# A change to a kernel

A Trainium2 kernel in Tile. Each change is traced through the code before it is run; then its result is given, and at the end why.

## The inputs

From the reference program:

~~~python
kernel_name = 'mk_conv_seq_d1_conv_nchw512_10f044'
def setup_inputs(seed: int = 0):
    np.random.seed(seed)
    _w = jnp.asarray
    def _rec_inputs():
        import jax
        import jax.numpy as jnp
        _gk = jax.random.key(seed)
        x = 7.22e-05 + 1 * jax.random.normal(jax.random.fold_in(_gk, 1), (16, 512, 32, 32), jnp.float32)
        return x
    x = _rec_inputs()
    def _L0_conv_setup():
        import jax, jax.numpy as jnp
        import numpy as np
        NUM_HEADS = 4
        NUM_GROUPS = 8
        EPS = 1e-05
        key = jax.random.key(seed)
        ks = jax.random.split(key, 4)
        b, c, h, w = (16, 512, 32, 32)
        x = jax.random.normal(ks[0], (b, c, h, w), dtype=jnp.float32)
        norm_gamma = jnp.ones((c,), dtype=jnp.float32)
        norm_beta = jnp.zeros((c,), dtype=jnp.float32)
        qkv_w = jax.random.normal(ks[1], (3 * c, c), dtype=jnp.float32) * c ** (-0.5)
        qkv_b = jnp.zeros((3 * c,), dtype=jnp.float32)
        proj_w = jax.random.normal(ks[2], (c, c), dtype=jnp.float32) * c ** (-0.5)
        proj_b = jnp.zeros((c,), dtype=jnp.float32)
        return {'x': x, 'norm_gamma': norm_gamma, 'norm_beta': norm_beta, 'qkv_w': qkv_w, 'qkv_b': qkv_b, 'proj_w': proj_w, 'proj_b': proj_b}
    _L0_conv_all = _L0_conv_setup()
    _L0_conv_in = {k: v for k, v in _L0_conv_all.items() if k in ('norm_gamma', 'norm_beta', 'qkv_w', 'qkv_b', 'proj_w', 'proj_b', )}
    del _L0_conv_all
    return {
        "x": x,
        "L0_conv_norm_gamma": _L0_conv_in["norm_gamma"],
        "L0_conv_norm_beta": _L0_conv_in["norm_beta"],
        "L0_conv_qkv_w": _L0_conv_in["qkv_w"],
        "L0_conv_qkv_b": _L0_conv_in["qkv_b"],
        "L0_conv_proj_w": _L0_conv_in["proj_w"],
        "L0_conv_proj_b": _L0_conv_in["proj_b"],
    }
~~~

## The kernel

This version passes the check below. Parts that the changes do not touch are left out, as marked.

~~~python
import math
from contextlib import ExitStack, nullcontext
import concourse.bass as bass
import concourse.tile as tile
from concourse import mybir
from concourse.bass import ds, ts
from concourse.masks import make_identity
from concourse._compat import with_exitstack
F32 = mybir.dt.float32
I32 = mybir.dt.int32
AF = mybir.ActivationFunctionType
ALU = mybir.AluOpType
AX = mybir.AxisListType
P = 128
HEADS = 4
GROUPS = 8
EPS = 1e-5
BLK = 32
HALF = 512
LIMIT = 1e20
URGENT = 40
class Norm:
    def __init__(self, nc, gn, ps, avg, neghalf, gamma, beta, ncc, n, tags=("acc", "acc")):
# ... lines 24 to 26 left out
        self.pin = lambda ins: ins
    def chunk(self, mv, x, c):
        for step in self.chunk_steps(mv, x, c):
            step()
# ... lines 31 to 38 left out
    def group(self, mv, first=0):
        for step in self.group_steps(mv, first):
            step()
        return self.result
    def group_steps(self, mv, first=0, sign=1.0):
# ... lines 44 to 52 left out
        def scale():
            ins = nc.vector.tensor_mul(tile_("sc"), t["rstd"], self.gamma[:, first : first + k])
            self.result = t["mu"], t["sc"]
            return ins
        return [
            lambda: nc.tensor.matmul(bank("pm"), self.avg, mv[:, :, 0], start=True, stop=True),
            lambda: nc.vector.tensor_sub(tile_("d"), mv[:, :, 0], t["pm"]),
            lambda: nc.vector.tensor_mul(tile_("d2"), t["d"], t["d"]),
            lambda: nc.vector.tensor_add(tile_("vv"), t["d2"], mv[:, :, 1]),
            lambda: nc.vector.tensor_scalar_mul(tile_("mu"), t["pm"], sign),
            lambda: nc.tensor.matmul(bank("pv"), self.avg, t["vv"], start=True, stop=True),
            lambda: nc.vector.tensor_scalar_add(tile_("ve"), t["pv"], EPS),
            lambda: nc.gpsimd.tensor_tensor(
                tile_("rstd"), t["ve"], self.neghalf[:, :k], ALU.pow
            ),
            scale,
        ]
    def shift(self, mu, sc, first=0):
        nc, k = self.nc, mu.shape[1]
        t = self.gn.tile([P, k], F32, tag="t", name="t")
        self.pin(nc.vector.tensor_mul(t, mu, sc))
        sh = self.gn.tile([P, k], F32, tag="sh", name="sh")
        self.pin(nc.vector.tensor_sub(sh, self.beta[:, first : first + k], t))
        return sh
    def apply(self, xn, x, sc, sh, c, on_scalar):
        i = slice(c, c + 1)
        if on_scalar:
            return self.nc.scalar.activation(
                xn, x, AF.Identity, bias=sh[:, i], scale=sc[:, i]
            )
        return self.nc.vector.tensor_scalar(xn, x, sc[:, i], sh[:, i], ALU.mult, ALU.add)
# ... lines 84 to 96 left out
):
    nc = tc.nc
    B, C, N = x.shape
    NCC = C // P
    NH2 = N // HALF
    NB = N // P
    GC = C // GROUPS
    SCALE = 1.0 / math.sqrt(C // HEADS)
    assert C // HEADS == P and P % GC == 0 and GC % 32 == 0 and NCC == 4 and NH2 == 2
    dims = (B, C, N, NCC, NH2, NB, GC, SCALE)
# ... lines 107 to 133 left out
KC = 2
# ... lines 135 to 184 left out
def fast_path(ctx, tc, x, sources, out, consts, flag, dims):
    nc = tc.nc
    B, C, N, NCC, NH2, NB, GC, SCALE = dims
# ... lines 188 to 201 left out
    lpool = ctx.enter_context(tc.tile_pool(name="l", bufs=1))
    upool = ctx.enter_context(tc.tile_pool(name="u", bufs=2))
    ypool = ctx.enter_context(tc.tile_pool(name="y", bufs=2))
    gn = ctx.enter_context(tc.tile_pool(name="gn", bufs=2))
    dpool = ctx.enter_context(tc.tile_pool(name="rows", bufs=4, space=DRAM))
    kept = ctx.enter_context(tc.tile_pool(name="kept", bufs=1, space=DRAM))
    ps_s = ctx.enter_context(tc.tile_pool(name="ps_s", bufs=2, space=PSUM))
    ps_o = ctx.enter_context(tc.tile_pool(name="ps_o", bufs=1, space=PSUM))
    ps_a = ctx.enter_context(tc.tile_pool(name="ps_a", bufs=2, space=PSUM))
    opening_banks = ExitStack()
    banks = {"first": opening_banks.enter_context(
        tc.tile_pool(name="ps_y", bufs=2, space=PSUM)
    )}
    def other_banks():
        opening_banks.close()
        banks["own"] = ctx.enter_context(tc.tile_pool(name="ps_z", bufs=1, space=PSUM))
    spans = one.tile([BLK, B * HEADS], F32, name="spans")
    ones = one.tile([BLK, 1], F32, name="ones")
    table = one.tile([P, 2, BLK], F32, name="table")
    xs, xb, vs, qs, ks, os_, ob = {}, {}, {}, {}, {}, {}, {}
    mvs, scaled, xw, qw = {}, {}, {}, {}
    old = min(OLD, B)
    every_x = xpool.tile([P, NCC * N], F32, tag="x", name="x")
    def load_x(b, chunks=range(NCC)):
        for c in chunks:
# ... lines 227 to 235 stand in the diff
    home = {
        h: tpool.tile([P, 4, HALF], F32, tag=f"home{h}", name=f"home_{h}") for h in "AB"
    }
    load_x(0)
    primer = one.tile([BLK, 1], F32, name="primer")
    nc.gpsimd.memset(ones, 1.0)
    nc.scalar.activation(primer, ones, AF.Exp)
    nc.vector.memset(avg, 0.0)
    for g in range(P // GC):
        nc.vector.memset(avg[ts(g, GC), ts(g, GC)], 1.0 / GC)
    nc.vector.memset(neghalf, -0.5)
    eps = one.tile([P, 1], F32, name="eps")
    nc.vector.memset(eps, EPS)
    nc.gpsimd.memset(table, 0.0)
    for t, src in ((gamma_sb, gamma), (beta_sb, beta)):
        nc.gpsimd.dma_start(t, src)
    norm = Norm(nc, gn, ps_o, avg, neghalf, gamma_sb, beta_sb, NCC, N, ("o0", "o1"))
    def stats_steps(b, c):
        mean, spread_ = table[:, 0, c : c + 1], table[:, 1, c : c + 1]
        t = {}
        def first():
# ... lines 257 to 266 left out
            nc.scalar.activation(t["junk"], xs[b, c], AF.Identity, accum_out=sums[:, 0:1])
            nc.scalar.mul(mean, sums[:, 0:1], 1.0 / N)
            nc.scalar.mul(sums[:, 1:2], sums[:, 0:1], -1.0 / N)
        def second():
            sums = t["sums"]
            nc.scalar.activation(
                t["junk"], xs[b, c], AF.Square, bias=sums[:, 1:2], accum_out=spread_
            )
        return first, second
    def stats_chunk(b, c):
        run(stats_steps(b, c))
    def stats_group(b):
# ... lines 279 to 282 left out
        def gather():
            t["all"] = lpool.tile([P, N], F32, tag="tt", name=f"groups_{b}")
            rows = t["all"][:, : 6 * BLK].rearrange("p (s j) -> p s j", s=3)
            both = t["both"] = t["all"][:, 6 * BLK : 6 * BLK + 2]
            ve = t["all"][:, 6 * BLK + 2 : 6 * BLK + 3]
# ... lines 288 to 291 left out
            v.bn_aggr(both, rows.rearrange("p s j -> p j s"))
            v.tensor_scalar_add(ve, both[:, 1:2], EPS)
            nc.gpsimd.tensor_tensor(both[:, 1:2], ve, neghalf[:, 0:1], ALU.pow)
        def scale():
            back = t["all"][:, 8 * BLK : 10 * BLK].rearrange("p (s j) -> p s j", s=2)
            v.transpose(back, t["both"].unsqueeze(2).to_broadcast([P, 2, BLK]))
            sc = gn.tile([P, NCC], F32, tag="sc", name="sc")
            v.tensor_mul(sc, back[:, 1, k], gamma_sb)
            sh = norm.shift(back[:, 0, k], sc)
            for c in range(NCC):
                scaled[b, c] = sc, sh, c
        def part(n, step):
            with tc.issue_after(added[b - 1, 1, n].ins), tc.high_priority(2 * URGENT):
                step()
        first, second = (2, 3) if b == 1 else (3, 4) if b <= old else (2, 2)
        return [lambda: part(first, gather), lambda: part(second, scale)]
    def normalise(b, c, half, on_scalar=True):
        t = xs[b, c][:, ts(half, HALF)]
        sc, sh, i = scaled[b, c]
        return norm.apply(t, t, sc, sh, i, on_scalar)
# ... lines 312 to 359 left out
        to = dst.rearrange("p (r k) d -> p r k d", k=KC)
# ... lines 361 to 435 left out
    def keep_factors(site, groups, t, sums, eng):
# ... lines 437 to 443 left out
        for g, have in groups:
# ... lines 445 to 447 left out
            for c in range(2):
                eng.dma_start(store[site, g, c][:, o, 0:2, :], t[:, i, :, c, :])
            eng.dma_start(store[site, g, 0][:, o, 2, :], s1[:, i])
            eng.dma_start(store[site, g, 0][:, o, 3, :], s2[:, i])
            eng.dma_start(store[site, g, 1][:, o, 2, :], s4[:, i])
    wv, beside, between = {}, {}, {}
    def stage_v():
# ... lines 455 to 463 left out
        for n in ("a11", "a21", "a22", "a12"):
            r, kk = int(n[1]) - 1, int(n[2]) - 1
            for k in range(KC):
                nc.sync.dma_start(
                    wv[n][:, k, :], qkv_wT[ts(KC * kk + k, P), ds(base + r * HC, HC)]
                )
    def keep_kept(site, part, eng):
        if site == "v":
            t = rpool.tile([P, 4, HALF], F32, tag=f"r{part}", name=f"kv_tt_{part}")
            tt = t[:, :2].rearrange("p s (f d) -> p s f d", d=P)
            beside["s4"] = t[:, 2].rearrange("p (f d) -> p f d", d=P)
        else:
            tt = lpool.tile([P, 2, 4, P], F32, tag="tt", name=f"kproj_tt_{part}")
        if part == 0 and site == "proj":
            beside["s4"] = beside["spare"].rearrange("p (f d) -> p f d", d=P)
        if part == 0:
            keep_factors(
                site, ((0, (0, 1)), (1, (0, 1))),
                beside["v"].rearrange("p f (k c d) -> p f k c d", k=KC, c=2),
                (tt[:, 0], tt[:, 1], beside["s4"]), eng,
            )
            return
        for i, (n, g, o) in enumerate((("s3", 2, 0), ("a22", 2, 1), ("s4", 3, 0))):
            one = slice(i, i + 1)
            keep_factors(
                site, ((g, (o,)),),
                wv[n].rearrange("p k (c d) -> p k c d", c=2).unsqueeze(1),
                (tt[:, 0, one], tt[:, 1, one], beside["s4"][:, one]), eng,
# ... lines 492 to 501 left out
    def run(units):
        for u in units:
            u()
    def strassen(name, mm, out_, width=HALF, upper_first=False, copy=None, seeded=False):
# ... lines 506 to 514 left out
        def kept_copy(n):
# ... lines 516 to 518 left out
            with tc.high_priority(URGENT):
# ... lines 520 to 522 left out
        def p1():
# ... lines 524 to 529 left out
            with tc.high_priority(URGENT):
# ... lines 531 to 556 left out
        units = {1: p1, 2: p2, 3: p3, 4: p4, 5: p5, 6: p6, 7: p7}
        return [units[i] for i in ((1, 5, 2, 6, 7, 4, 3) if upper_first else ORDER)]
    results_of = {}
    shift = {"now": 0, "next": 0}
    def two_levels(name, site, b, blocks, finish, sums="make", homes="BBBB", prepare=None):
# ... lines 562 to 564 left out
        def placed():
            return tc.high_priority(URGENT) if opening else nullcontext()
        def part(g, i, row=None):
# ... lines 568 to 590 left out
        def make_sum(g, m):
# ... lines 592 to 597 left out
            with ExitStack() as order:
                if sums == "keep" and g == 0 and m in ("t1", "t2"):
                    order.enter_context(tc.issue_after(added[b - 1, 1, NB - 1].ins))
                    order.enter_context(tc.high_priority(URGENT))
# ... lines 602 to 613 left out
        def group_units(g):
# ... lines 615 to 629 left out
            def mm(acc, j, first):
# ... lines 631 to 633 left out
                with tc.issue_after(latest["product"].ins) if last else nullcontext():
                    for i in range(n):
                        latest["product"] = nc.tensor.matmul(
# ... lines 637 to 639 left out
            def out_(which, a, c=None):
# ... lines 641 to 648 left out
                else:
                    if g == 0:
                        turns = b < old and (b > 0 or site not in range(PAIRS))
                        turns = turns and (site != "proj" or b + 1 < old)
                        shift["now"] = shift["next"] if turns else 0
                        shift["next"] = (shift["next"] + turns) % 3
                    R[g] = rpool.tile(
                        [P, 2, 2, HALF], F32, tag=f"r{(g - shift['now']) % 3}",
# ... lines 657 to 663 left out
                with (
                    tc.high_priority(2 * URGENT if first else URGENT),
# ... lines 666 to 671 left out
            def empty(dst, src, row):
# ... lines 673 to 679 left out
                for i, f in enumerate(group):
# ... lines 681 to 684 left out
                    nc.scalar.activation(
                        dst[:, i, :], src[:, i, :], AF.Identity,
                        bias=projb_sb[:, o : o + 1],
# ... lines 688 to 692 left out
            def unit(*steps):
                def one():
                    for f in steps:
# ... lines 696 to 701 left out
            def end():
                combine(g)
                if g == len(OUTER) - 1:
                    with placed():
                        run(pending)
# ... lines 707 to 732 left out
        def add(o, i, j, row=None):
            def one():
                latest["added"] = nc.vector.tensor_add(
                    part(*o, row), part(*i, row), part(*j, row)
                )
            pending.append(one)
        def done(which, i, j):
            if prepare:
                pending.append(lambda: finish(which, part(*i), None))
                pending.append(lambda: finish(which, None, part(*j)))
                return
            pending.extend(
                lambda r=r: finish(which, r, part(*i, r), part(*j, r)) for r in range(2)
            )
        def combine(g):
            if g == 1 and opening:
                pending.append(lambda: result("c11", 0))
                add((1, 1), (0, 0), (1, 1), 0)
                add((1, 0), (1, 1), (0, 1), 0)
                def lower():
                    with tc.issue_after(latest["outer"].ins):
                        result("c11", 1)
                        nc.vector.tensor_add(part(1, 1, 1), part(0, 0, 1), part(1, 1, 1))
                pending.extend((lambda: None, lower))
            elif g == 1:
                if site == "v":
                    add((1, 1), (0, 0), (1, 1))
                done("c11", (0, 0), (1, 0))
                if site != "v":
                    add((1, 1), (0, 0), (1, 1))
                add((1, 0), (1, 1), (0, 1))
            elif g == 2 and opening:
                add((2, 0), (1, 1), (2, 0), 0)
            elif g == 2:
                add((2, 0), (1, 1), (2, 0))
                done("c22", (2, 0), (0, 1))
                done("c21", (2, 0), (2, 1))
                if prepare:
                    pending.append(lambda: finish("c12", part(1, 0), None))
            elif g == 3 and opening:
                def rest():
                    result("c12", 0)
                    beside["scores"] = latest["result"]
                    with tc.issue_after(latest["result"].ins):
                        for o, i, j in (((1, 0), (1, 1), (0, 1)), ((2, 0), (1, 1), (2, 0))):
                            nc.vector.tensor_add(part(*o, 1), part(*i, 1), part(*j, 1))
# ... lines 779 to 786 left out
            elif g == 3 and prepare:
                pending.append(lambda: finish("c12", None, part(3, 0)))
# ... lines 789 to 793 left out
        def result(which, r):
# ... lines 795 to 798 left out
            latest["result"] = finish(which, r, part(*i, r), part(*j, r))
# ... lines 800 to 812 left out
    def qk_groups(b, pair):
        def finish(which, r, a, c):
# ... lines 815 to 818 left out
            return nc.vector.scalar_tensor_tensor(
                st[b, h][:, ts(half, HALF)], a, qkb_sb[:, i : i + 1], c, ALU.add, ALU.add
# ... lines 821 to 826 left out
    def v_units(b, jj):
        def mm(acc, i, first):
            wi, bn = wv[FACTORS[i][0]], FACTORS[i][1]
            for k in range(KC):
                for g in range(2):
# ... lines 832 to 838 left out
                    run(between.pop((jj, i, 2 * k + g), ()))
# ... lines 840 to 852 left out
    def v_groups(b):
        rows = {}
        def finish(which, h, a, c):
            pair, half = int(which[1]) - 1, int(which[2]) - 1
            if h == 0:
                rows["to"] = ypool.tile(
                    [P, KC, HALF], F32, tag="y", name=f"vt_{b}_{pair}_{half}"
                )
            t = c if which == "c22" else a
            i = 2 * pair + h
            nc.vector.scalar_tensor_tensor(t, a, vb_sb[:, i : i + 1], c, ALU.add, ALU.add)
# ... lines 864 to 867 left out
        to = u.rearrange("p (q i j) -> p j q i", q=n, i=BLK)
# ... lines 869 to 878 left out
    def read_v(b, pair, half, rows):
        n = P // BLK
        if (b, pair) not in vs:
            vs[b, pair] = vpool.tile(
                [P, NH2, 2, P, NB // NH2], F32, tag="v", name=f"v_{b}_{pair}"
# ... lines 884 to 891 left out
    def wide_x(b, r, n):
        return xw[b][:, ts(r, KC * N)].rearrange("p (k n) -> p k n", k=KC)[
            :, :, ds(S3[n], W3)
        ]
    def thirds(b):
# ... lines 897 to 904 left out
        def parts(G):
# ... lines 906 to 908 left out
        def block(G, i, r, ch):
            f = THIRDS[G % count][i]
            if f in RAW_B:
                return xw[b][:, ds(raw_at(f, r, ch), H3)]
# ... lines 913 to 916 left out
        def all_blocks(G, r, ch):
            group = THIRDS[G % count]
            if group[0] in RAW_B:
# ... lines 920 to 923 left out
                return xw[b][:, ds(begin, 2 * d)].rearrange(
                    "p (i q) -> p i q", q=d
                )[:, :, ds(first_ - begin, H3)]
            return forms[G][:, r, : size(G), ts(ch, H3)]
        def make_forms(G):
            p, g = parts(G)
# ... lines 930 to 935 left out
            for i, (f, op, a, c) in enumerate(FORMS_B[g]):
                made[f] = forms[G][:, :, i, :]
                eng = nc.vector
                (eng.tensor_add if op == "+" else eng.tensor_sub)(made[f], of(a), of(c))
# ... lines 940 to 947 left out
        def make_sum(G, m):
            p, g = parts(G)
# ... lines 950 to 961 left out
            with ExitStack() as order:
                if G == 0 and m in ("t1", "t2"):
                    order.enter_context(tc.issue_after(added[b - 1, 1, NB - 1].ins))
                    order.enter_context(tc.high_priority(URGENT))
# ... lines 966 to 979 left out
        def load_weights(G, t):
            p, g = parts(G)
# ... lines 982 to 987 left out
        def sum_weights(G):
            p, g = parts(G)
            if raw(G):
                w = [wts[G, t] for t in range(2)]
                with tc.issue_after(late["third"].ins), tc.high_priority(URGENT):
                    inner_weights(w, size(G), ("s1",))
        def more_weights(G):
            if raw(G):
                w = [wts[G, t] for t in range(2)]
                with tc.high_priority(URGENT):
                    behind(added[max(added)], lambda: inner_weights(w, size(G), ("s3",)))
        def keep_weights(G, t):
            p, g = parts(G)
            if raw(G) and not (first and G in SECOND):
                nc.sync.dma_start(store3[p, g, t], wts[G, t][:, : size(G)])
        def evict(dst, src, row, G):
            p, g = parts(G)
# ... lines 1005 to 1012 left out
            for i, f in enumerate(group):
# ... lines 1014 to 1016 left out
                nc.scalar.activation(
                    dst[:, i, :], src[:, i, :], AF.Identity, bias=column(BIASED[f], p, row)
# ... lines 1019 to 1032 left out
        def group_units(G):
# ... lines 1034 to 1043 left out
                    latest["product"] = nc.tensor.matmul(
                        acc[:, ts(i, H3)], wts[G, t][:, i, slot, :], moving,
                        start=(start and i == 0), stop=True, skip_group_check=True,
                    )
            def out_(which, a, c=None):
# ... lines 1049 to 1056 left out
                step = slots[-1] - slots[0] if n > 1 else 1
# ... lines 1058 to 1099 left out
            def unit(k):
                def one():
# ... lines 1102 to 1107 left out
                    if waiting and late["heads"]:
                        run(waiting)
# ... lines 1110 to 1115 left out
        def turn_part(p, h, part):
            half, q = divmod(part, 2)
# ... lines 1118 to 1123 left out
            to = u[:, h].rearrange("p (q i j) -> p j q i", q=n, i=BLK)[:, ds(2 * q, 2)]
            of = made["vt"][:, h, ts(part, Q)].rearrange("p (j q i) -> p j q i", q=n, i=BLK)
# ... lines 1126 to 1139 left out
        def combine(G):
            p, g = parts(G)
# ... lines 1142 to 1144 left out
            def op(add, o, i, j, frees=()):
                def one():
                    a, c = at(i), at(j)
                    (nc.vector.tensor_add if add else nc.vector.tensor_sub)(at(o), a, c)
                    free(*frees)
                pending.append((G, one))
            def final(m, n, add, i, j, frees=()):
                def qk():
                    head_tiles(b, p)
                    dst = qw[b, p][m // 2][:, :, ds(S3[n], W3)]
                    (nc.vector.tensor_add if add else nc.vector.tensor_sub)(dst, at(i), at(j))
# ... lines 1156 to 1161 left out
                def v():
                    if "vt" not in made:
                        made["vt"] = vpool.tile([P, KC, N], F32, tag="v", name=f"vt_{b}")
                    (nc.vector.tensor_add if add else nc.vector.tensor_sub)(
                        made["vt"][:, :, ds(S3[n], W3)], at(i), at(j)
# ... lines 1167 to 1169 left out
            def alone(m, n, i, scale):
                def one():
                    head_tiles(b, p)
                    for row in range(2):
                        dst = qw[b, p][m // 2][:, row, ds(S3[n], W3)]
                        nc.scalar.activation(
                            dst, at(i, row), AF.Identity,
                            bias=column("k-v" if m else "q+v", p, row), scale=scale,
# ... lines 1178 to 1184 left out
            def turn(*parts_):
                for h in range(2):
                    for part in parts_:
                        pending.append((G, lambda h=h, part=part: turn_part(p, h, part)))
# ... lines 1189 to 1258 left out
    def form_steps(p, c):
        made = {}
        def load():
            for m, base in enumerate((0, 2 * C, C)):
                nc.sync.dma_start(
                    builder["tiles"][m // 2][:, ds(2 * (m % 2), 2)],
                    qkv_wT[:, ds(base + p * Q + c * P, P)].rearrange(
# ... lines 1266 to 1273 left out
        def add(first, last):
            def of(what):
                return quads(2 * what[0] + what[1]) if isinstance(what, tuple) else made[what]
            for f, op, a, e in FORMS_A[first:last]:
                eng = nc.vector
                made[f] = slot(f)
                made["last"] = (eng.tensor_add if op == "+" else eng.tensor_sub)(
                    made[f], of(a), of(e)
                )
        def send(first, last):
            t = builder["tiles"]
            for i, n, src in (
                (0, 4, t[2]), (4, 2, t[1][:, 2:4]), (6, 1, t[0][:, ds(OVER[6], 1)]),
                (7, 1, t[0][:, ds(OVER[14], 1)]), (8, 3, spare),
            ):
                if first <= i < last:
                    nc.sync.dma_start(forms_kept[p, c][:, ds(i, n)], src)
        def send_raw():
            for f, n in ((9, 2), (4, 1), (5, 1)):
                m, k = RAW_A[f]
                t = builder["tiles"][(2 * m + k) // 4]
                nc.sync.dma_start(
                    forms_kept[p, c][:, ds(kept_a.index(f), n)],
                    t[:, ds((2 * m + k) % 4, n)],
# ... lines 1298 to 1301 left out
        return (
            load, lambda: behind(added[max(added)], lambda: add(0, 3)),
            lambda: behind(added[max(added)], lambda: add(3, 6)),
            first_sends,
            lambda: behind(added[max(added)], lambda: add(6, 9)),
            lambda: behind(added[max(added)], lambda: add(9, 11)), lambda: send(6, 11),
        )
    def load_quads(p, g, c, w, eng):
        at = [kept_a.index(f) for f in THIRDS[g]]
        if len(at) == 2 and at[1] == at[0] + 1:
            eng.dma_start(w[:, :, 0:2, :], forms_kept[p, c][:, ds(at[0], 2)])
            return
        for i, k in enumerate(at):
            eng.dma_start(w[:, i, 0:2, :], forms_kept[p, c][:, k])
# ... lines 1316 to 1346 left out
    def lay_builder():
        def at(head, half, step):
            s, h = divmod(half + 16 * head, 2)
            extras.setdefault((s, h), []).append(step)
# ... lines 1351 to 1356 left out
        for head, tasks in BUILD:
            for what, half, *pace in tasks:
                if what == "clear":
                    at(head, half, builder.clear)
                elif what == "forms":
                    steps = form_steps(*chunks.pop(0))
                    for i, step in zip(FORM_STEPS[pace[0]], steps):
                        at(head, half + i, step)
# ... lines 1365 to 1374 left out
    def v_block(b, h, j):
        v, n = vs[b, h // 2], NB // NH2
        return v[:, h % 2, j, :] if b == 0 else v[:, j // n, h % 2, :, j % n]
    def proj_groups(b):
# ... lines 1379 to 1384 left out
        def prepare(which):
# ... lines 1386 to 1389 left out
            eng = nc.sync if own else nc.gpsimd
            dma = eng.dma_start(t, place(which)(x))
# ... lines 1392 to 1411 left out
    steps = B * HEADS * NB
# ... lines 1413 to 1421 left out
    def score(s, half):
        b, h, j = where(s)
        sc = ps_s.tile([P, HALF], F32, tag="s", name=f"s_{s}_{half}")
        with tc.issue_after(latest["product"].ins) if s + half == 0 else nullcontext():
# ... lines 1426 to 1430 left out
        with tc.high_priority(URGENT):
            exps[s] = nc.scalar.activation(ps[s][:, ts(half, HALF)], sc, AF.Exp, scale=SCALE)
        if not (h == 1 and j == 6 and 0 < b < B - 1):
            running_sum(s, half)
    def running_sum(s, half):
        b, h, j = where(s)
        by_half = b == B - 1
        i = ts(half, HALF) if by_half else ds(0, N)
# ... lines 1439 to 1448 left out
    def denominators(b, h):
# ... lines 1450 to 1454 left out
        part = lpool.tile([P, N // BLK], F32, tag="part", name=f"part_{b}_{h}")
        nc.vector.tensor_reduce(part, tt, AX.X, ALU.add)
        l = lpool.tile([BLK, 4, BLK], F32, tag="l", name=f"l_{b}_{h}")
        nc.vector.tensor_add(l[:, 0, :], part[ts(0, BLK), :], part[ts(1, BLK), :])
        nc.vector.tensor_add(l[:, 1, :], part[ts(2, BLK), :], part[ts(3, BLK), :])
# ... lines 1460 to 1483 left out
    def spread_inverse(b, h, step):
        if step == 0:
# ... lines 1486 to 1492 left out
    def last_division(b, h):
# ... lines 1494 to 1496 left out
        for half in range(NH2):
# ... lines 1498 to 1521 left out
    def divide(b, h):
        r = rinv.pop((b, h))
        for i in (ts(0, HALF), ts(1, HALF)) if b == B - 1 else (ds(0, N),):
            nc.vector.tensor_mul(os_[b, h][:, i], os_[b, h][:, i], r[:, i])
    def bias_of_v(b, h):
        nc.scalar.activation(os_[b, h], os_[b, h], AF.Identity, bias=vb_sb[:, h : h + 1])
    def spread(plan, units, first, last):
        for i, u in enumerate(units):
            plan[first + i * (last - first) // len(units)].append(u)
# ... lines 1531 to 1536 left out
    def products(plan, units, last, sizes=None):
        spread(plan, [None] * len(units), 0, last or NB)
        sizes = SIZES[sizes or last]
        assert sum(sizes) == len(units)
        for n in sizes:
            halfway.append(units[:n])
            units = units[n:]
# ... lines 1544 to 1559 left out
    def last_loads(what):
        if what == "x":
            late["y"] = []
            for c in range(NCC):
                t = every_x[:, ts(c, N)]
                for i in (ds(0, HALF), ds(HALF, Q), ds(HALF + Q, Q)) if c == 0 else (
                    ds(0, HALF), ds(HALF, HALF)
# ... lines 1567 to 1599 left out
    def last_bias():
        with tc.issue_after(exps[max(exps)].ins):
            for c in range(NCC):
                nc.scalar.activation(
                    late["y"][c], late["y"][c], AF.Identity, bias=projb_sb[:, c : c + 1]
                )
    def last_projection(b):
        y, bl = late["y"], ob[b]
        x_, w_, z_, kept_ = {}, {}, {}, {}
        def mm(acc, r, p, first, ks=range(KC), columns=slice(None)):
            for k in ks:
                latest["product"] = nc.tensor.matmul(
                    acc, late["w"][p][:, ds((r * KC + k) * P, P)],
                    bl[FACTORS[p][1]][k][:, columns], start=(first and k == 0), stop=(k == KC - 1), skip_group_check=True,
                )
        def add(row, r, half, a, done):
# ... lines 1616 to 1635 left out
        with tc.high_priority(URGENT):
# ... lines 1637 to 1647 left out
        with tc.high_priority(URGENT), tc.issue_after(latest["difference"].ins):
            late["span"]()
            total, row = late["total"]
            summed = nc.vector.tensor_reduce(total[:, :1], spans, AX.X, ALU.add)
        for r in range(2):
            mm(z_[r], r, 2, True, (1,))
            with tc.issue_after(summed.ins):
                latest["added"] = add(0, r, 0, z_[r], True)
# ... lines 1656 to 1666 left out
        with tc.high_priority(URGENT), tc.issue_after(latest["added"].ins):
            nc.vector.transpose(row, total)
            nc.vector.tensor_reduce(all_, row[:1], AX.X, ALU.add)
# ... lines 1670 to 1672 left out
        with tc.issue_after(tested.ins):
            for r in range(2):
                add(0, r, 1, kept_["u2", r], False)
            add(0, 0, 1, w_[0], True)
        for r in range(2):
            mm(x_[r], r, 7, False)
            copy(r, "u3")
            add(1, r, 1, kept_["u3", r], True)
            add(1, r, 0, kept_["u3", r], False)
        mm(w_[1], 1, 3, True, (1,))
        add(0, 1, 1, w_[1], True)
        v = banks["own"].tile([P, HALF], F32, tag="y", name="lv_0")
        mm(v, 0, 4, True)
        add(1, 0, 0, v, True)
# ... lines 1687 to 1700 left out
    def plan_head(b, h):
# ... lines 1702 to 1709 left out
        if h == 0:
# ... lines 1711 to 1718 left out
            else:
# ... lines 1720 to 1722 left out
                for c in range(KC):
                    for half, step in enumerate(stats_steps(1, c)):
                        plan[4 + 2 * c].append(lambda step=step: behind_exp(step))
        elif h == 1:
# ... lines 1727 to 1733 left out
            else:
# ... lines 1735 to 1737 left out
                units = [
                    lambda c=c: behind_exp(lambda: stats_chunk(b + 1, c)) for c in chunks
                ]
                if b >= old:
                    for c in chunks:
                        for i, step in enumerate(stats_steps(b + 1, c)):
                            at = (0, 1, 2, 2, 3, 4, 4, 5)[2 * c + i]
                            add_at(plan, at, lambda step=step: behind_exp(step))
                elif b > 0:
                    for i, u in enumerate(units):
                        n = plan[(3 + i) // 2]
                        n.insert(0 if i % 2 else len(n), u)
                else:
                    spread(plan, units, 1, 3)
                gather, scale = stats_group(b + 1)
                if b == 0:
                    plan[3].append(gather)
                    plan[4].insert(0, scale)
                elif b >= old:
                    add_at(plan, 7, gather)
                    add_at(plan, 7, scale)
                else:
                    plan[4].insert(0, gather)
                    plan[5].insert(0, scale)
                for r in range(2):
                    units = [
                        lambda c=c, half=half: normalise(b + 1, c, half, b > 0 or c % 2 == 1)
                        for c in range(KC * r, KC * r + KC) for half in range(NH2)
                    ]
                    if b >= old:
                        for i, u in enumerate(units):
# ... lines 1769 to 1772 left out
                    plan[5 + r] += units if b > 0 else [
                        lambda u=u: behind_exp(u) for u in units
# ... lines 1775 to 1777 left out
            if b == 0:
                for part in range(2):
                    plan[1 + part].append(lambda part=part: behind(
                        latest["worst"], lambda: keep_kept("v", part, nc.sync)
                    ))
                plan[5].append(stage_proj)
        elif b + 1 == B:
            if h == 2:
                units = two_levels("last", "proj", b, lambda: late["two"], None)[0]
                late["units"] = units[2:]
                products(plan, units[:2], NB, "last 2")
# ... lines 1789 to 1792 left out
            else:
                os_[b, h] = opool.tile([P, N], F32, tag="o", name=f"o_{b}_{h}")
                products(plan, late["units"], NB, "last 3")
# ... lines 1796 to 1826 left out
    def warm(n, name):
        acc = ps_s.tile([P, HALF], F32, tag="s", name=name)
        for _ in range(n):
            ins = nc.tensor.matmul(acc[:, :P], avg, avg, start=True, stop=True)
            tc.keep_in_program_order(ins)
    def open_image(units):
        pin = tc.keep_in_program_order
        mvs[0] = gn.tile([P, NCC, 2], F32, tag="mv", name="mv_0")
        mean, var = ([mvs[0][:, c, i : i + 1] for c in range(NCC)] for i in range(2))
        act, dve = nc.scalar, nc.vector
        def sum_(o, i, j, add=False, eng=dve):
            return pin((eng.tensor_add if add else eng.tensor_sub)(o, i, j))
        class Chain:
            def __init__(self, *chunks):
# ... lines 1841 to 1844 left out
                self.pm = [
# ... lines 1846 to 1848 left out
            def small(self, n, k=None):
                k, n = k or len(self.c), f"{n}{self.c[0]}"
                return gn.tile([P, k], F32, tag=n, name=f"{n}_{self.c[0]}")
            def pivot(self, i, column):
                pin(nc.tensor.matmul(self.pm[i], avg, column, start=True, stop=True))
            def about_on_scalar(self, i):
                c, sq = self.c[i], self.small("sq", 1)
                pin(act.activation(
                    self.e[:, i, 0:1], self.pm[i], AF.Identity, scale=-1.0, bias=mean[c]
                ))
                pin(act.activation(sq, self.pm[i], AF.Square, scale=-1.0, bias=mean[c]))
                pin(act.activation(self.e[:, i, 1:2], sq, AF.Identity, bias=var[c]))
            def about(self, i):
                c, d = self.c[i], self.e[:, i, 0:1]
                pin(dve.tensor_sub(d, mean[c], self.pm[i]))
                pin(dve.scalar_tensor_tensor(
                    self.e[:, i, 1:2], d, d, var[c], ALU.mult, ALU.add
                ))
            def product(self):
                bank = ps_s.tile([P, HALF], F32, tag="s", name=f"pe_{self.c[0]}")
                n = 2 * len(self.c)
                pin(nc.tensor.matmul(
                    bank[:, :n], avg, self.e.rearrange("p c k -> p (c k)"),
                    start=True, stop=True,
                ))
                t = bank[:, :n].rearrange("p (c k) -> p c k", k=2)
                self.off, self.both = t[:, :, 0], t[:, :, 1]
            def power_on_scalar(self):
                sq, ve, rest = self.small("d2"), self.small("ve"), self.small("rest")
                pin(act.activation(sq, self.off, AF.Square))
                pin(act.activation(rest, self.both, AF.Identity, bias=eps))
# ... lines 1880 to 1889 stand in the diff
                self.rstd = self.small("rstd")
                return pin(nc.gpsimd.tensor_tensor(
                    self.rstd, ve, neghalf[:, : len(self.c)], ALU.pow
                ))
            def minus_mean(self):
                self.mu = self.small("mu")
                pin(dve.tensor_scalar_mul(self.mu, self.off, -1.0))
# ... lines 1897 to 1902 stand in the diff
                    self.sc, self.rstd, gamma_sb[:, self.c[0] : self.c[-1] + 1]
                ))
            def shift(self, i):
                c, o = self.c[i], slice(i, i + 1)
                scaled[0, c] = self.sc, self.sh, i
                pin(dve.scalar_tensor_tensor(
                    self.sh[:, o], self.mu[:, o], self.sc[:, o], beta_sb[:, c : c + 1],
                    ALU.mult, ALU.add,
                ))
        def stats_on_vector(c):
            st = gn.tile([P, NH2, 6], F32, tag="st", name=f"st_{c}")
            steps = [
                lambda h=h: pin(dve.bn_stats(st[:, h, :], xs[0, c][:, ts(h, HALF)]))
                for h in range(NH2)
            ]
            steps.append(lambda: pin(
                dve.bn_aggr(mvs[0][:, c, :], st.rearrange("p h s -> p (h s)"))
            ))
            return steps, st[:, 0, 1:2]
        def stats_on_scalar(c):
            junk = lpool.tile([P, N], F32, tag="tt", name="junk_0")
            off = gn.tile([P, 1], F32, tag="off", name="off")
            root = math.sqrt(N)
            def first():
                pin(act.activation(
                    junk, xs[0, c], AF.Identity, scale=1.0 / N, accum_out=mean[c]
                ))
            def second():
                pin(act.mul(off, mean[c], -1.0 / root))
                pin(act.activation(
                    junk, xs[0, c], AF.Square, bias=off, scale=1.0 / root, accum_out=var[c]
                ))
            return first, second
        def quarter(c, i):
            t = xs[0, c][:, ts(i, Q)]
# ... lines 1938 to 1999 stand in the diff
        lower.minus_mean()
        sum_(wv["s2"], wv["s1"], wv["a11"])
        with tc.high_priority(URGENT):
            lower.scale()
        for i in range(2):
            lower.shift(i)
        for half in range(NH2):
            for c in range(KC, NCC):
                pin(normalise(0, c, half, c % 2 == 1))
        for k in range(KC):
            last = sum_(bl["t2"][k], bl["b22"][k], bl["t1"][k])
        with tc.issue_after(last.ins):
            for k in range(KC):
                nc.vector.tensor_sub(bl["t3"][k], bl["t2"][k], bl["b11"][k])
            nc.vector.tensor_sub(wv["s3"], wv["a11"], wv["a21"])
            for k in range(KC):
                nc.vector.tensor_sub(bl["t4"][k], bl["b21"][k], bl["t2"][k])
            nc.vector.tensor_sub(wv["s4"], wv["a12"], wv["s2"])
        return last
    stage_v()
    stage_blocks(0)
# ... lines 2021 to 2027 stand in the diff
            next(groups[i])()
    next_v, next_qk = [], [qk_groups(0, 1)]
    with tc.issue_after(opened.ins):
        ahead["qk_0_1"]()
    stage_blocks(1)
    stage_sums(1)
    biased = {(h + 2) * NB + 2: h for h in range(HEADS - 1)}
    biased[HEADS * NB + 6] = HEADS - 1
    lay_builder()
    plan = []
    for s in range(steps + 1):
        units = []
        if s < steps:
            b, h, j = where(s)
            if j == 0:
                left = carry.pop() if carry else []
                plan = plan_head(b, h)
                if left:
                    halfway[0] = left + halfway[0]
            units = plan[j]
            if j == NB - 1 and h == 2 and b + 1 < old:
                next_v.append(v_groups(b + 1))
                next_qk.append(qk_groups(b + 1, 1))
                units.append(ahead[f"v_{b + 1}"])
        if NB < s < steps and s % NB == 1:
            denominators(*where(s - 2)[:2])
        for half in range(NH2):
            if s < steps:
# ... lines 2056 to 2070 left out
            if halfway and s < steps:
                with order:
                    run(halfway.pop(0))
            n = (len(units) + 1) // 2
            run(u for u in units[half * n : (half + 1) * n] if u)
            run(extras.pop((s, half), ()))
# ... lines 2077 to 2079 left out
            if h == 1 and j > 0 and late.get("reads"):
                run(late.pop("reads"))
        if s < steps and h == 1 and j == 6 and 0 < b < B - 1:
# ... lines 2083 to 2085 left out
    with tc.high_priority(URGENT):
        denominators(B - 1, HEADS - 1)
    last_projection(B - 1)
def general_path(ctx, tc, x, sources, out, consts, dims):
    nc = tc.nc
    B, C, N, NCC, NH2, NB, GC, SCALE = dims
# ... lines 2092 to 2107 left out
    def product(lhs, rhs):
        acc = ps_a.tile([P, HALF], F32, tag="acc", name="g_acc")
        for c in range(NCC):
            nc.tensor.matmul(acc, lhs(c), rhs(c), start=(c == 0), stop=(c == NCC - 1))
        return acc
    with tc.For_i(0, B, 1) as b:
# ... lines 2114 to 2119 left out
        for c in range(NCC):
            nc.gpsimd.dma_start(xs[c], x[ds(b, 1), ts(c, P), :].rearrange("b p n -> (b p) n"))
            norm.chunk(mv, xs[c], c)
        mu, sc = norm.group(mv)
        sh = norm.shift(mu, sc)
        for c in range(NCC):
            norm.apply(xn[c], xs[c], sc, sh, c, True)
        for j in range(NB):
            acc = product(lambda c: xn[c][:, ts(j, P)], lambda c: wqkv[c][:, 2 * C : 3 * C])
            nc.scalar.copy(vs[j], acc)
        for h in range(HEADS):
            for w in range(2):
                i = w * HEADS + h
                for half in range(NH2):
                    acc = product(
                        lambda c: wqkv[c][:, ts(i, P)], lambda c: xn[c][:, ts(half, HALF)]
                    )
                    nc.scalar.activation(
                        q[w][:, ts(half, HALF)], acc, AF.Identity, bias=qkb_sb[:, i : i + 1]
# ... lines 2139 to 2141 left out
            for pair in range(NB // 2):
                s = ps_s.tile([P, 2, N], F32, tag="s", name="g_s")
                for i in range(2):
                    for half in range(NH2):
# ... lines 2146 to 2152 left out
                for i in range(2):
                    p = rows.tile([P, N], F32, tag="p", name="g_p")
                    nc.scalar.activation(
                        p, s[:, i, :], AF.Exp, bias=nmax[:, i : i + 1], scale=SCALE,
# ... lines 2157 to 2161 left out
            for qb, p in enumerate(ps):
                nc.scalar.activation(p, p, AF.Identity, scale=rinv[:, qb : qb + 1])
# ... lines 2164 to 2175 left out
                nc.scalar.activation(
                    o[h][:, ts(qb, P)], acc[:, :P], AF.Identity, bias=vb_sb[:, h : h + 1]
                )
        for i in range(NCC):
            for half in range(NH2):
                acc = product(lambda c: wproj[c][:, ts(i, P)], lambda c: o[c][:, ts(half, HALF)])
                y = work.tile([P, HALF], F32, tag="y", name="g_y")
                nc.scalar.activation(y, acc, AF.Identity, bias=projb_sb[:, i : i + 1])
                nc.gpsimd.tensor_add(y, y, xs[i][:, ts(half, HALF)])
                nc.gpsimd.dma_start(
                    out[ds(b, 1), ts(i, P), ts(half, HALF)].rearrange("b p n -> (b p) n"), y
                )
def kernel(**inputs):
# ... lines 2189 to 2211 left out
    args = [
        nc.dram_tensor(f"in_{n}", v.shape, mybir.dt.from_np(v.dtype), kind="ExternalInput").ap()
        for n, v in arrays.items()
    ]
    args.append(nc.dram_tensor("out_y", (b, c, h * w), F32, kind="ExternalOutput").ap())
    with tile.TileContext(nc) as tc:
        attention_block(tc, *args)
    r = run_bass_kernel_spmd(nc, [{f"in_{n}": v for n, v in arrays.items()}], core_ids=[0])
    return r.results[0]["out_y"].reshape(b, c, h, w)
~~~

## The check

Each version is built for the chip and then run in the instruction-level simulator with its race detector on. The run must end, and the outputs must be finite and agree with the reference within bounds. A version can fail by a data race, a semaphore race, a deadlock, NaN or inf, wrong values, a read of memory that it has not written, or a refusal by the build. The simulator fills memory that was never written with NaN and refuses most reads of bytes that still belong to an earlier tile. Tile gives a tile its slot at its first write; tiles of one tag take their slots in the order in which the code first writes them, while other ready work may be reordered; a deadlock over slots is found when the kernel is built. The race detector takes semaphore waits and drains, with what follows from them, as order. Queue order serves between TensorE's matmuls and transposes, except in the row-tile case below; on another engine it does not order a compute instruction's write after an earlier compute instruction's read, whatever the distance. It also counts as data races, when nothing orders them, two engines on one PSUM bank and 32-partition quadrant, reads included; two matmuls from different row tiles of one tiling mode into one bank and quadrant; and two Pool instructions in which different Q7 cores both read or both write the same 16 partitions, the cores being counted from each operand's start partition. A wait on an engine's compute instruction covers its earlier compute instructions. Most reads of SBUF or PSUM bytes last written under another tensor's name are refused, padding included.

## Change 1, to the kernel above

~~~diff
--- before.py
+++ after.py
@@ -227,9 +227,10 @@
             if b not in xw:
                 xw[b] = every_x
             xs[b, c] = xw[b][:, ts(c, N)]
-            for half in range(NH2 if b == 0 else 1):
-                i = ts(half, HALF) if b == 0 else ds(0, N)
-                eng = nc.gpsimd if b > 0 else nc.scalar if half == 1 else nc.sync
+            parts = 1 if b > 0 else 2 * NH2 if c == 0 else NH2
+            for part in range(parts):
+                i = ts(part, N // parts)
+                eng = nc.gpsimd if b > 0 else nc.scalar if part % 2 == 1 else nc.sync
                 dma = eng.dma_start(xs[b, c][:, i], x[b, ts(c, P), i])
                 if b > 0:
                     tc.keep_in_program_order(dma)
@@ -1880,10 +1881,15 @@
                 pin(act.activation(ve, sq, AF.Identity, scale=-1.0, bias=rest))
                 return self.root(ve)
             def power(self):
-                sq, ve = self.small("d2"), self.small("ve")
-                pin(act.activation(sq, self.off, AF.Square))
+                self.square()
+                return self.power_of_square()
+            def square(self):
+                self.sq = self.small("d2")
+                pin(act.activation(self.sq, self.off, AF.Square))
+            def power_of_square(self):
+                ve = self.small("ve")
                 pin(dve.scalar_tensor_tensor(
-                    ve, self.both, EPS, sq, ALU.add, ALU.subtract
+                    ve, self.both, EPS, self.sq, ALU.add, ALU.subtract
                 ))
                 return self.root(ve)
             def root(self, ve):
@@ -1897,6 +1903,12 @@
                 for i in range(len(self.c)):
                     o = slice(i, i + 1)
                     pin(dve.tensor_sub(self.mu[:, o], self.mu[:, o], self.pm[i]))
+            def minus_mean_on_scalar(self):
+                self.mu, off = self.small("mu"), self.e[:, 0, 0:1]
+                pin(act.activation(off, self.off, AF.Identity, scale=-1.0))
+                pin(act.activation(
+                    self.mu, self.pm[0], AF.Identity, scale=-1.0, bias=off
+                ))
             def scale(self):
                 self.sc, self.sh = self.small("sc"), self.small("sh")
                 pin(dve.tensor_mul(
@@ -1938,62 +1950,61 @@
             sc, sh, k = scaled[0, c]
             pin(norm.apply(t, t, sc, sh, k, i == c == 0))
         upper, lower = [Chain(c) for c in range(KC)], Chain(KC, KC + 1)
+        def urgent(step, *args):
+            with tc.high_priority(URGENT):
+                return step(*args)
         warm(9, "warm_0")
         steps, pivot = stats_on_vector(0)
         run(steps[:1])
         upper[0].pivot(0, pivot)
         run(steps[1:])
+        urgent(upper[0].about, 0)
         warm(3, "warm_1")
-        upper[0].about_on_scalar(0)
+        urgent(upper[0].product)
+        warm(4, "warm_2")
+        urgent(upper[0].power_on_scalar)
+        urgent(upper[0].minus_mean_on_scalar)
         steps, pivot = stats_on_vector(1)
         run(steps[:1])
         upper[1].pivot(0, pivot)
-        sum_c, square_c = stats_on_scalar(KC)
-        with tc.high_priority(URGENT):
-            upper[0].product()
-            warm(4, "warm_2")
-            upper[0].power_on_scalar()
         run(steps[1:])
-        with tc.high_priority(URGENT):
-            upper[1].about(0)
-            upper[0].minus_mean()
-            upper[1].product()
-        warm(5, "warm_3")
-        sum_c()
-        with tc.high_priority(URGENT):
-            upper[0].scale()
-            pooled = upper[1].power()
-            upper[0].shift(0)
-            quarter(0, 1)
+        urgent(upper[1].about, 0)
+        urgent(upper[1].product)
+        warm(2, "warm_3")
+        urgent(upper[1].square)
+        urgent(upper[0].scale)
+        urgent(upper[0].shift, 0)
+        urgent(quarter, 0, 1)
+        urgent(quarter, 0, 0)
+        pooled = urgent(upper[1].power_of_square)
+        urgent(upper[1].minus_mean_on_scalar)
         with tc.issue_after(pooled.ins):
             for t, src in ((qkb_sb, qk_b), (vb_sb, v_b), (projb_sb, proj_b)):
                 nc.gpsimd.dma_start(t, src)
-        quarter(0, 0)
+        sum_c, square_c = stats_on_scalar(KC)
+        sum_c()
         pin(normalise(0, 0, 1))
-        upper[1].minus_mean()
-        upper[1].scale()
-        upper[1].shift(0)
+        steps, pivot = stats_on_vector(NCC - 1)
+        run(steps[:1])
+        urgent(upper[1].scale)
+        urgent(upper[1].shift, 0)
         quarter(1, 0)
-        lower.pivot(0, mean[KC])
+        quarter(1, 1)
         square_c()
-        quarter(1, 1)
         lower.about_on_scalar(0)
         pin(normalise(0, 1, 1))
-        steps, pivot = stats_on_vector(NCC - 1)
-        run(steps)
         xb[0] = halves([xs[0, c] for c in range(NCC)], "x")
         bl = xb[0]
-        def urgent(step, *args):
-            with tc.high_priority(URGENT):
-                step(*args)
+        between[0, 1, 2] = [lambda: urgent(lower.pivot, 0, mean[KC])]
         between[1, 1, 1] = [lambda: run(units[:1])]
         between[1, 1, 2] = [lambda: urgent(lower.pivot, 1, pivot)]
         run(units[1:2])
         sum_(bl["t1"][0], bl["b12"][0], bl["b11"][0])
         sum_(wv["s1"], wv["a21"], wv["a22"], True)
+        run(steps[1:])
         urgent(lower.about, 1)
         sum_(bl["t1"][1], bl["b12"][1], bl["b11"][1])
-        between[0, 5, 0] = [lambda: urgent(lower.product)]
+        between[0, 5, 1] = [lambda: urgent(lower.product), lambda: run(units[3:4])]
         run(units[2:3])
         with tc.high_priority(URGENT):
             beside["pow"] = lower.power()
@@ -2021,7 +2032,7 @@
     units = staggered([v_units(0, 0), v_units(0, 1)], (0, 0))
     opened = open_image(units)
     with tc.issue_after(opened.ins):
-        run(units[3:-1])
+        run(units[4:-1])
         stage_sums(0)
         groups = [iter(units[-1:])] + [iter(us) for us in qk_groups(0, 0)]
         for i in FIRST_UNITS:
~~~

### Trace

1. The diff's hunks, in order.
   - `load_x`: for b = 0, chunk 0 loads in 4 parts and chunks 1 to 3 in 2. Queues alternate between sync and scalar.
   - `power` becomes `square` plus `power_of_square`, with tags `d2…` and `ve…`.
   - New `minus_mean_on_scalar`: it writes `self.e[:, 0, 0:1]` and `mu`, and reads the product bank and `pm[0]`.
   - `open_image`: chains are reordered and `warm` counts change. Upper `minus_mean` moves to ScalarE, chunk 3's statistics are split, and `lower.pivot(0, …)` moves into `between[0, 1, 2]`. `lower.product` moves to `between[0, 5, 1]`, followed by `units[3:4]`.
   - The caller runs `units[4:-1]` instead of `units[3:-1]`.

2. Loads. N = 1024 and NH2 = 2. Chunk 0 has parts = 4 and `ts(part, 256)`, giving 0:256, 256:512, 512:768 and 768:1024. Chunks 1 to 3 have parts = 2, giving 0:512 and 512:1024. For b > 0 there is one part, 0:1024. Every column is covered once, and source and destination use the same `i`. The first `bn_stats` reads columns 0:512, which now come from two DMAs on two queues. DMA queues do not order one another, but both writes are on the tile before that read is traced, so the read depends on both. This place is sound.

3. Split power. `square` writes `self.sq` from `self.off`. `power_of_square` computes `(both + EPS) - sq`, the same formula as before. For upper[1], `square` runs after `product`, and `power_of_square` runs later, after the two `quarter` calls on chunk 0. `lower.power()` calls both halves. Does every path set `self.sq` first? Yes: upper[0] uses `power_on_scalar`, which has its own local `sq`.

4. `minus_mean_on_scalar`. Is the value the same? The old code gave mu = -off, then mu - pm. The new one writes `off = -self.off`, then mu = -pm + off, which is equal. `self.e[:, 0, 0:1]` was the product matmul's moving operand, and that matmul is traced earlier, so the overwrite is ordered as a write after a read. The bias is a [P, 1] SBUF operand, and ScalarE may read PSUM, so both instructions are legal. The second reads what the first wrote on the same engine. That is a tracked dependency and receives a wait.

5. `ps_s` slots, tag "s", two buffers. The first writes are warm_0, warm_1, pe_0, warm_2, pe_1, warm_3, in that order. pe_1 can take pe_0's slot once pe_0's readers finish. These are `power_on_scalar` (Square and Identity) and `minus_mean_on_scalar` (Identity), all coded before `upper[1].product`. None needs pe_1, so no cycle arises. pe_2 comes next. pe_1's last readers are `power_of_square` and upper[1]'s `minus_mean_on_scalar`, both written before the units run.

6. Upper chains. upper[0]: `pivot(0, pivot)`, then `about`, `product`, `power_on_scalar`, `minus_mean_on_scalar`, `scale`, `shift`, `quarter`. Each reads something already written: `mean[0]` and `var[0]` come from the `bn_aggr` in `run(steps[1:])`, before `urgent(upper[0].about, 0)`. upper[1] has the same order: pivot, `run(steps[1:])`, about, product, square, power_of_square, mean, scale, shift. `quarter(1, 0)` follows `upper[1].shift`.

7. Lower chain, element 0. The new text runs in this order:
   - `sum_c()` writes `mean[KC]`.
   - `square_c()` writes `var[KC]`.
   - `lower.about_on_scalar(0)` runs directly.
   - `pin(normalise(0, 1, 1))`, then `xb[0] = halves(…)`.
   - `between[0, 1, 2] = [lambda: urgent(lower.pivot, 0, mean[KC])]` only stores a closure.
   - `run(units[1:2])` is the first line that can reach it.

   Does anything write `lower.pm[0]` before `about_on_scalar(0)`? The old code had the direct line `lower.pivot(0, mean[KC])` ahead of `square_c()`, and the diff removes it. The `lower.about_on_scalar(0)` line is unchanged context and stays where it was.

8. What that call reads. Its first instruction is `act.activation(self.e[:, i, 0:1], self.pm[i], AF.Identity, scale=-1.0, bias=mean[c])`, and the second squares the same `self.pm[i]`. Only `pivot` writes `pm`, through `matmul(self.pm[i], avg, column, …)`. Could the stored closure run earlier? `between` is consumed by `run(between.pop((jj, i, 2 * k + g), ()))` inside `v_units`' `mm`. No unit runs in `open_image` before `run(units[1:2])`, and the entry is not in the dictionary until after the read is traced.

9. Could a dependency place the pivot ahead anyway? Dependencies follow traced accesses. The ACT read is traced first and the PE write second, which yields at most a write-after-read edge from the activation to the pivot, the wrong direction. `high_priority` on the pivot cannot reverse it.

10. Which bytes are read? The construction of `self.pm` (1841 to 1848) is left out apart from its head, though it is made per `Chain`. If lower's `pm[0]` is its own tile, it has no write and hence no slot at the read, so the bytes are unwritten or still another tile's. Only if it were a view shared with an upper chain would the read meet a finite but foreign mean, giving wrong statistics instead. The per-chain construction favours the first case.

11. Remaining places. `lower.pivot(1)` at `between[1, 1, 2]` precedes `lower.about(1)`, which is coded after `run(units[1:2])`. Chunk 3's `run(steps[1:])` also precedes `about(1)`. Its pivot column `st[:, 0, 1:2]` is written by `steps[:1]`, before the units. `units[3]` now runs nested in `units[2]`, and the caller starts from 4, so no unit is run twice or dropped. The accumulator allocation of those nested units lies in left-out lines and is not judged.

12. Weighing. The read in step 7 occurs on every schedule and comes before anything else questionable. The activation consumes `lower.pm[0]` with no earlier write, so the expected first failure is a read of memory never written or not yet owned. A builder refusal of the same read, or wrong values through a shared view, are the lesser alternatives.

Verdict before the run: it reads memory that it has not written, or goes out of bounds (chance of passing: 4 in 100).

### Result

The version read memory that it had not written, or went out of bounds.

~~~text
RuntimeError: Attempt to read data for psum tensor pm_2_250 (id: 3) accessed memory that's potentially conflicting with
  - pm_0_246 (line 1847, id: 1)
~~~

## Trying a fix

Step 7 found it: `pm_2` is the bank of `lower.pm[0]`, still holding `pm_0`'s bytes when `lower.about_on_scalar(0)` reads it. The pivot moved into the units must precede its reader, so moving the reader behind `run(units[1:2])` keeps the change's placement.

~~~diff
--- before.py
+++ after.py
@@ -1992,5 +1992,4 @@
         quarter(1, 1)
         square_c()
-        lower.about_on_scalar(0)
         pin(normalise(0, 1, 1))
         xb[0] = halves([xs[0, c] for c in range(NCC)], "x")
@@ -2000,4 +1999,5 @@
         between[1, 1, 2] = [lambda: urgent(lower.pivot, 1, pivot)]
         run(units[1:2])
+        lower.about_on_scalar(0)
         sum_(bl["t1"][0], bl["b12"][0], bl["b11"][0])
         sum_(wv["s1"], wv["a21"], wv["a22"], True)
~~~

`run(units[1:2])` likely runs `units[0]` through the (1, 1, 1) entry, and that consumes (0, 1, 2), so the pivot is traced before the moved reader. `mean[KC]` and `var[KC]` are already written, and `lower.product` comes later. No tile is added. The risks are the left-out unit order, the pinned ScalarE order around the units' copies, and the nested `units[3:4]`, whose accumulators have not been reached by a run. They are moderate. Chance of passing: 80 in 100.

The patched version passed the check.

The pass confirms that `lower.pivot(0, …)` is now traced before its reader; the forecast had inferred this from a unit order that lies in left-out lines. The patch cures the fault and keeps the pivot inside the units. It gives up the early place of `about_on_scalar(0)`, now coded behind the whole of `run(units[1:2])`, later than its inputs require; the patched version was not run on a chip. The printed lines show no second place to mend.

## Why change 1 failed

The deciding rule comes from the check's text: a tile owns its slot only from its first write, and most reads of bytes that still belong to an earlier tile are refused. Before the change, the direct `lower.pivot(0, mean[KC])` ahead of `square_c()` protected the reader.

A chip would be harmed too, by the code's arithmetic (not run): the deviation would use stale bytes, while `lower.minus_mean()` later subtracts the real `self.pm[i]`, so the pivots no longer cancel in the mean.

The trace in hindsight. Steps 7 to 9 decided it and hold. The message settles the doubt in step 10 in favour of its first case: lower's `pm[0]` is a tile of its own whose bytes were still another tile's, not a view shared under one name. Step 11's claim that `units[3]` runs nested in `units[2]`, and its order of pivot 1 before `about(1)`, rest on the left-out lines of `staggered` and `v_units`; the patched version keeps both arrangements and passes.

To carry over. When a tile's producer is moved from a direct call into a deferred closure, check that each consumer of that tile is coded behind the point where the closure runs, including calls that appear in the diff only as unchanged context.
